# FFN block-scale computation moved from GpSimd to the Vector engine, with block maxima held in spare columns of the up-projection PSUM banks

A Trainium2 kernel in raw Bass, reviewed for correctness before it was run.

## The reference

~~~python
import numpy as np
import jax
import jax.numpy as jnp
def _softmax(x, axis=-1):
    return jax.nn.softmax(x, axis=axis)
def _gelu(x):
    return jax.nn.gelu(x, approximate=True)
def _silu(x):
    return jax.nn.silu(x)
def _sigmoid(x):
    return jax.nn.sigmoid(x)
def _layernorm(x, axis=-1, eps=1e-05):
    m = jnp.mean(x, axis=axis, keepdims=True)
    v = jnp.var(x, axis=axis, keepdims=True)
    return (x - m) / jnp.sqrt(v + eps)
def _scatter_add(tgt, idx, src, axis=0):
    return tgt.at[idx].add(src)
def _segment_sum(src, seg, n):
    return jax.ops.segment_sum(src, seg, n)
kernel_name = 'mk_hybrid_d1_jaxref_r8_807b40'
def setup_inputs(seed: int=0):
    np.random.seed(seed)
    _w = jnp.asarray
    def _L0_attn_a_setup():
        import jax, jax.numpy as jnp
        import numpy as np
        H = 16
        DH = 64
        M = 32
        ITERS = 6
        K = 13
        def moore_penrose_inverse(a, iters=ITERS):
            a_abs = jnp.abs(a)
            col = a_abs.sum(axis=-1)
            row = a_abs.sum(axis=-2)
            z = jnp.swapaxes(a, -1, -2) / (jnp.max(col) * jnp.max(row))
            I = jnp.eye(a.shape[-1], dtype=a.dtype)
            for _ in range(iters):
                az = a @ z
                z = 0.25 * z @ (13 * I - az @ (15 * I - az @ (7 * I - az)))
            return z
        key = jax.random.key(seed)
        k1, k2, k3, k4 = jax.random.split(key, 4)
        b, n, dim = (4, 512, 128)
        inner = H * DH
        x = jax.random.normal(k1, (b, n, dim), dtype=jnp.float32)
        w_qkv = jax.random.normal(k2, (dim, 3 * inner), dtype=jnp.float32) * 0.02
        w_conv = jax.random.normal(k3, (H, 1, K, 1), dtype=jnp.float32) * 0.1
        w_fc = jax.random.normal(k4, (inner, dim), dtype=jnp.float32) * 0.02
        b_fc = jnp.zeros((dim,), dtype=jnp.float32)
        return {'x': x, 'w_qkv': w_qkv, 'w_conv': w_conv, 'w_fc': w_fc, 'b_fc': b_fc}
    _L0_attn_a_in = _L0_attn_a_setup()
    def _L0_attn_b_setup():
        import jax, jax.numpy as jnp
        import numpy as np
        from jax import lax
        N_EMBD = 128
        N_HEAD = 16
        HEAD_DIM = N_EMBD // N_HEAD
        EPS = 1e-06
        B, T = (4, 256)
        def _feature_map(x):
            return jax.nn.elu(x) + 1.0
        key = jax.random.key(seed)
        ks = jax.random.split(key, 5)
        scale = 1.0 / np.sqrt(N_EMBD)
        return {'x': jax.random.normal(ks[0], (B, T, N_EMBD), jnp.float32), 'W_attn': jax.random.normal(ks[1], (N_EMBD, 3 * N_EMBD), jnp.float32) * scale, 'b_attn': jax.random.normal(ks[2], (3 * N_EMBD,), jnp.float32) * 0.01, 'W_proj': jax.random.normal(ks[3], (N_EMBD, N_EMBD), jnp.float32) * scale, 'b_proj': jax.random.normal(ks[4], (N_EMBD,), jnp.float32) * 0.01}
    _L0_attn_b_in = _L0_attn_b_setup()
    def _L0_ffn_setup():
        import jax, jax.numpy as jnp
        import numpy as np
        BLOCK = 16
        _GRID = jnp.array([0.0, 0.5, 1.0, 1.5, 2.0, 3.0, 4.0, 6.0], dtype=jnp.float32)
        _MID = jnp.array([0.25, 0.75, 1.25, 1.75, 2.5, 3.5, 5.0], dtype=jnp.float32)
        def fp4_quant_dequant(x):
            shape = x.shape
            xb = x.reshape(shape[:-1] + (shape[-1] // BLOCK, BLOCK))
            scale = jnp.max(jnp.abs(xb), axis=-1, keepdims=True) / 6.0
            scale = jnp.maximum(scale, jnp.float32(1e-12))
            xn = xb / scale
            idx = jnp.searchsorted(_MID, jnp.abs(xn))
            q = _GRID[idx] * jnp.sign(xn) * scale
            return q.reshape(shape)
        def fp4_linear(x, w):
            xq = fp4_quant_dequant(x)
            wq = fp4_quant_dequant(w)
            return jnp.einsum('bsk,nk->bsn', xq, wq)
        key = jax.random.key(seed)
        k1, k2, k3, k4 = jax.random.split(key, 4)
        H, I = (128, 352)
        x = jax.random.normal(k1, (4, 512, H), dtype=jnp.float32)
        w_gate = jax.random.normal(k2, (I, H), dtype=jnp.float32) * 0.02
        w_up = jax.random.normal(k3, (I, H), dtype=jnp.float32) * 0.02
        w_down = jax.random.normal(k4, (H, I), dtype=jnp.float32) * 0.02
        return {'x': x, 'w_gate': w_gate, 'w_up': w_up, 'w_down': w_down}
    _L0_ffn_in = _L0_ffn_setup()
    _d = {'L0_attn_a_x': _L0_attn_a_in['x'], 'L0_attn_a_w_qkv': _L0_attn_a_in['w_qkv'], 'L0_attn_a_w_conv': _L0_attn_a_in['w_conv'], 'L0_attn_a_w_fc': _L0_attn_a_in['w_fc'], 'L0_attn_a_b_fc': _L0_attn_a_in['b_fc'], 'L0_attn_b_W_attn': _L0_attn_b_in['W_attn'], 'L0_attn_b_b_attn': _L0_attn_b_in['b_attn'], 'L0_attn_b_W_proj': _L0_attn_b_in['W_proj'], 'L0_attn_b_b_proj': _L0_attn_b_in['b_proj'], 'L0_ffn_w_gate': _L0_ffn_in['w_gate'], 'L0_ffn_w_up': _L0_ffn_in['w_up'], 'L0_ffn_w_down': _L0_ffn_in['w_down']}
    _x0 = _d['L0_attn_a_x']
    _d['L0_attn_a_x'] = jax.random.normal(jax.random.fold_in(jax.random.key(seed), 1), (2, 2048, 128), dtype=_x0.dtype)
    del _x0
    return _d
def reference(L0_attn_a_x, L0_attn_a_w_qkv, L0_attn_a_w_conv, L0_attn_a_w_fc, L0_attn_a_b_fc, L0_attn_b_W_attn, L0_attn_b_b_attn, L0_attn_b_W_proj, L0_attn_b_b_proj, L0_ffn_w_gate, L0_ffn_w_up, L0_ffn_w_down):
    def _L0_attn_a_ref(x, w_qkv, w_conv, w_fc, b_fc):
        import jax, jax.numpy as jnp
        import numpy as np
        H = 16
        DH = 64
        M = 32
        ITERS = 6
        K = 13
        def moore_penrose_inverse(a, iters=ITERS):
            a_abs = jnp.abs(a)
            col = a_abs.sum(axis=-1)
            row = a_abs.sum(axis=-2)
            z = jnp.swapaxes(a, -1, -2) / (jnp.max(col) * jnp.max(row))
            I = jnp.eye(a.shape[-1], dtype=a.dtype)
            for _ in range(iters):
                az = a @ z
                z = 0.25 * z @ (13 * I - az @ (15 * I - az @ (7 * I - az)))
            return z
        b, n, dim = x.shape
        scale = DH ** (-0.5)
        qkv = x @ w_qkv
        q, k, v = jnp.split(qkv, 3, axis=-1)
        split_heads = lambda t: t.reshape(b, n, H, DH).transpose(0, 2, 1, 3)
        q, k, v = (split_heads(q) * scale, split_heads(k), split_heads(v))
        l = n // M
        q_l = q.reshape(b, H, M, l, DH).sum(axis=3) / l
        k_l = k.reshape(b, H, M, l, DH).sum(axis=3) / l
        sim1 = jnp.einsum('bhid,bhjd->bhij', q, k_l)
        sim2 = jnp.einsum('bhid,bhjd->bhij', q_l, k_l)
        sim3 = jnp.einsum('bhid,bhjd->bhij', q_l, k)
        attn1 = jax.nn.softmax(sim1, axis=-1)
        attn2 = jax.nn.softmax(sim2, axis=-1)
        attn3 = jax.nn.softmax(sim3, axis=-1)
        attn2_inv = moore_penrose_inverse(attn2)
        out = attn1 @ attn2_inv @ (attn3 @ v)
        res = jax.lax.conv_general_dilated(out, w_conv, window_strides=(1, 1), padding=((K // 2, K // 2), (0, 0)), feature_group_count=H, dimension_numbers=('NCHW', 'OIHW', 'NCHW'))
        out = out + res
        out = out.transpose(0, 2, 1, 3).reshape(b, n, H * DH)
        out = out @ w_fc + b_fc
        return out
    def _L0_attn_b_ref(x, W_attn, b_attn, W_proj, b_proj):
        import jax, jax.numpy as jnp
        import numpy as np
        from jax import lax
        N_EMBD = 128
        N_HEAD = 16
        HEAD_DIM = N_EMBD // N_HEAD
        EPS = 1e-06
        B, T = (4, 256)
        def _feature_map(x):
            return jax.nn.elu(x) + 1.0
        Bb, Tt, C = x.shape
        qkv = x @ W_attn + b_attn
        q, k, v = jnp.split(qkv, 3, axis=-1)
        def to_heads(t):
            return t.reshape(Bb, Tt, N_HEAD, HEAD_DIM).transpose(1, 0, 2, 3)
        q = _feature_map(to_heads(q))
        k = _feature_map(to_heads(k))
        v = to_heads(v)
        def step(carry, inp):
            kv, ksum = carry
            qt, kt, vt = inp
            kv = kv + kt[..., :, None] * vt[..., None, :]
            ksum = ksum + kt
            num = jnp.einsum('bhi,bhij->bhj', qt, kv)
            den = jnp.einsum('bhi,bhi->bh', qt, ksum)[..., None] + EPS
            return ((kv, ksum), num / den)
        init = (jnp.zeros((Bb, N_HEAD, HEAD_DIM, HEAD_DIM), x.dtype), jnp.zeros((Bb, N_HEAD, HEAD_DIM), x.dtype))
        _, y = lax.scan(step, init, (q, k, v))
        y = y.transpose(1, 0, 2, 3).reshape(Bb, Tt, C)
        return y @ W_proj + b_proj
    def _L0_ffn_ref(x, w_gate, w_up, w_down):
        import jax, jax.numpy as jnp
        import numpy as np
        BLOCK = 16
        _GRID = jnp.array([0.0, 0.5, 1.0, 1.5, 2.0, 3.0, 4.0, 6.0], dtype=jnp.float32)
        _MID = jnp.array([0.25, 0.75, 1.25, 1.75, 2.5, 3.5, 5.0], dtype=jnp.float32)
        def fp4_quant_dequant(x):
            shape = x.shape
            xb = x.reshape(shape[:-1] + (shape[-1] // BLOCK, BLOCK))
            scale = jnp.max(jnp.abs(xb), axis=-1, keepdims=True) / 6.0
            scale = jnp.maximum(scale, jnp.float32(1e-12))
            xn = xb / scale
            idx = jnp.searchsorted(_MID, jnp.abs(xn))
            q = _GRID[idx] * jnp.sign(xn) * scale
            return q.reshape(shape)
        def fp4_linear(x, w):
            xq = fp4_quant_dequant(x)
            wq = fp4_quant_dequant(w)
            return jnp.einsum('bsk,nk->bsn', xq, wq)
        gate = fp4_linear(x, w_gate)
        y = fp4_linear(x, w_up)
        h = jax.nn.silu(gate) * y
        return fp4_linear(h, w_down)
    x = L0_attn_a_x
    x = x + _L0_attn_a_ref(_layernorm(x, axis=-1), L0_attn_a_w_qkv, L0_attn_a_w_conv, L0_attn_a_w_fc, L0_attn_a_b_fc)
    x = x + _L0_ffn_ref(_layernorm(x, axis=-1), L0_ffn_w_gate, L0_ffn_w_up, L0_ffn_w_down)
    x = x + _L0_attn_b_ref(_layernorm(x, axis=-1), L0_attn_b_W_attn, L0_attn_b_b_attn, L0_attn_b_W_proj, L0_attn_b_b_proj)
    x = x + _L0_ffn_ref(_layernorm(x, axis=-1), L0_ffn_w_gate, L0_ffn_w_up, L0_ffn_w_down)
    return x
_drawn_inputs = setup_inputs
def setup_inputs(seed=0):
    import zlib
    import numpy as np
    out = dict(_drawn_inputs(seed))
    spreads = {'L0_attn_a_b_fc': (0.0, 0.1)}
    factors = {'L0_attn_a_w_qkv': 8.0,
     'L0_attn_a_w_conv': 8.0,
     'L0_attn_a_w_fc': 8.0,
     'L0_attn_b_b_attn': 5.357,
     'L0_attn_b_b_proj': 5.565,
     'L0_ffn_w_gate': 2.859,
     'L0_ffn_w_up': 2.781,
     'L0_ffn_w_down': 2.786}
    for name, (base, spread) in spreads.items():
        noise = np.random.default_rng([zlib.crc32(name.encode()), seed]).standard_normal(out[name].shape)
        drawn = base * np.exp(spread * noise) if base else spread * noise
        out[name] = jnp.asarray(drawn.astype(out[name].dtype))
    for name, factor in factors.items():
        out[name] = (out[name] * factor).astype(out[name].dtype)
    return out
~~~

## The kernel before

This version passed the check below.

Parts that the change does not touch are left out, as marked.

~~~python
from contextlib import ExitStack
import concourse.bass as bass
from concourse import mybir
F32 = mybir.dt.float32
BF16 = mybir.dt.bfloat16
ALU = mybir.AluOpType
ACT = mybir.ActivationFunctionType
AX = mybir.AxisListType.X
P = 128
B, N = 2, 2048
NT = N // P
TILES = B * NT
H, DH, M = 16, 64, 32
SEG = N // M
HM = H * M
KW = 13
HALO = KW // 2
WO = 114
WI = WO + 2 * HALO
NW = 3
GRP = NW * WO
NG = -(-N // GRP)
NPAD = NG * GRP + 2 * HALO
HG = 4
U = HG * B
CH = H * DH // P
ITERS = 6
F = 352
FK = (P, P, F - 2 * P)
BLK = 16
PN = TILES // 2
QN = TILES // 4
FILL = 4
HB, D = 16, 8
QD = 4
QW = QD * P
RG = 4
HR = HB // RG
VW = D + HR * D
RND = 4194304.0
RND_MIN = RND * (1.0 + 2.0 ** -7)
GATE_BANK, X_BANK, T_BANK, OUT_BANK = 0, 7, 5, 5
FRONT_A, FRONT_B, SCORE_BANK, STATE_BANK, NUM_BANK = 7, 0, 1, 5, 6
ATT_FILL = {13: -4, 19: -3, 25: -2, 31: -1}
LIN_FILL = {27: -4, 28: -3, 29: -2, 31: -1}
TIE = 1.0 - 2.0 ** -23
SQ = (RND / 6.0) ** 0.5
def build(nc, x_d, wqkv_d, wqkvT_d, band_d, wfc_d, bfc_d, wattn_d, battn_d, wproj_d, bproj_d,
          wg_d, wu_d, wd_d, eye_d, scaled_eye_d, tri_d, blockmask_d, headones_d, rowhead_d, valid_d, centre_d, out_d):
    with ExitStack() as ctx:
        def sb(name, shape, dt=F32):
            return ctx.enter_context(nc.sbuf_tensor(name, shape, dt))
        class Signals(dict):
            def __missing__(self, name):
                self[name] = ctx.enter_context(nc.semaphore(name))
# ... lines 56 to 60 left out
        X = sb("X", [P, TILES, P])
# ... lines 62 to 72 left out
        AT = arena[:, :].rearrange("p (g n) -> p g n", g=HG)
        XN = part(TILES * P).rearrange("p (t c) -> p t c", c=P)
# ... lines 75 to 79 left out
        XNT = xnt[:, :].rearrange("p (b n) -> p b n", b=B)
# ... lines 81 to 122 left out
        NWT = 6 * P + F
# ... lines 124 to 127 left out
        offset = sb("offset", [P, NWT], BF16)
        blk = sb("blk", [P, 3, NWT // BLK])
        xoff = sb("xoff", [P, QD * P], BF16)
        hoff = [sb("hoff0", [P, 2 * F], BF16), sb("hoff1", [P, 2 * F], BF16)]
        xblk = sb("xblk", [P, 3, QD * P // BLK])
        hblk = [sb("hblk0", [P, 3, 2 * F // BLK]), sb("hblk1", [P, 3, 2 * F // BLK])]
        wattn = sb("wattn", [P, 3 * P])
        bias_v = sb("bias_v", [P, P])
# ... lines 136 to 140 left out
        headones = sb("headones", [P, HB])
        rowhead = sb("rowhead", [P, HR])
        one = sb("one", [P, 1])
        used[0] = 0
        xb = part(QW).rearrange("p (k c) -> p k c", c=P)
        xbT, eq, ek, qk = (part(QW) for _ in range(4))
        phq, phk, kcum, qn = ([part(QW) for _ in range(2)] for _ in range(4))
        pk = [part(QW).rearrange("p (k c) -> p k c", c=P) for _ in range(2)]
        masked = [part(HB * P).rearrange("p (h t) -> p h t", t=P) for _ in range(2)]
        raw = part(2 * QW)
        den, rden = (part(QD * HB).rearrange("p (k h) -> p k h", h=HB) for _ in range(2))
        rdenB = part(QW)
        state, ynT = ([part(P) for _ in range(2)] for _ in range(2))
        qbd = [t[:, :].rearrange("p (h t) -> p h t", t=QW) for t in (wqkv, sb("qbd1", [P, HR * QW]))]
        vbd = [t[:, 0:QD * HB * VW].rearrange("p (k n) -> p k n", k=QD) for t in (early0, early1)]
        ps = ctx.enter_context(nc.psum_tensor("ps", [P, 8, 512], F32))
        psf = ps[:, :, :].rearrange("p a b -> p (a b)")
        def banks(k, n, width):
            return psf[:, k * 512:(k + n) * 512].rearrange("p (u n) -> p u n", n=width)
        def ffn_tiles(p, n):
            return p * TILES + n
        def ffn_pairs(p, n):
            return p * PN + n
        def ffn_quads(p, n):
            return p * QN + n
        def x_bank(q):
            return T_BANK if q > 0 else GATE_BANK
        def up_banks(r):
            return ps[:, 1 + 2 * (r % 2):3 + 2 * (r % 2), 0:F]
        def lin_states(n):
            return n - n // NT if n > 0 else 0
        block = ctx.enter_context(nc.Block())
        @block.sync
        def _(sp):
            xv = x_d.rearrange("b (t p) c -> p (b t) c", p=P)
            for q in range(TILES // QD):
                sp.dma_start(X[:, q * QD:(q + 1) * QD, :], xv[:, q * QD:(q + 1) * QD, :]).then_inc(s[f"x_loaded{q}"], 16)
            sp.wait_ge(s["wn_zeroed"], 1)
            for j, w in enumerate((wg_d, wu_d)):
                sp.dma_start(wn[:, 3 * j * P:(3 * j + 2) * P].rearrange("p (c n) -> p c n", n=P),
                             w[0:2 * P, :].rearrange("(c p) n -> p c n", p=P)).then_inc(s["ffn_loaded"], 16)
                sp.dma_start(wn[0:FK[2], (3 * j + 2) * P:(3 * j + 3) * P], w[2 * P:F, :]).then_inc(s["ffn_loaded"], 16)
            sp.dma_start(wn[:, 6 * P:NWT], wd_d).then_inc(s["ffn_loaded"], 16)
            for t, d in ((eye, eye_d), (kI, scaled_eye_d), (valid, valid_d), (tri, tri_d), (blockmask, blockmask_d),
                         (headones, headones_d), (rowhead, rowhead_d),
                         (centre, centre_d)):
                sp.dma_start(t[tuple(slice(None) for _ in t.shape)], d).then_inc(s["consts_loaded"], 16)
            sp.dma_start(wqkv[:, :], wqkv_d[:, 0:2 * H * DH]).then_inc(s["a_loaded"], 16)
            sp.dma_start(wqkvT, wqkvT_d.rearrange("(c p) n -> p c n", p=P)).then_inc(s["a_loaded"], 16)
            sp.dma_start(wfc[:, :, :], wfc_d.rearrange("(c p) n -> p c n", p=P)).then_inc(s["a_loaded"], 16)
            sp.dma_start(bfc[:, :], bfc_d.rearrange("(a n) -> a n", a=1).to_broadcast([P, P])).then_inc(s["a_loaded"], 16)
            sp.dma_start(band[:, :, :], band_d).then_inc(s["a_loaded"], 16)
            sp.dma_start(wattn[:, :], wattn_d).then_inc(s["b_loaded"], 16)
            for k in range(2):
                sp.dma_start(bias_qk[:, k:k + 1], battn_d[k * P:(k + 1) * P].rearrange("(p a) -> p a", a=1)).then_inc(s["b_loaded"], 16)
            sp.dma_start(bias_v[:, :], battn_d[2 * P:3 * P].rearrange("(a n) -> a n", a=1).to_broadcast([P, P])).then_inc(s["b_loaded"], 16)
            sp.dma_start(wproj[:, :], wproj_d).then_inc(s["b_loaded"], 16)
            sp.dma_start(bproj[:, :], bproj_d.rearrange("(a n) -> a n", a=1).to_broadcast([P, P])).then_inc(s["b_loaded"], 16)
            ov = out_d.rearrange("b (t p) c -> p (b t) c", p=P)
            for k in range(QN):
                sp.wait_ge(s["f_x_done"], ffn_pairs(1, 2 * k + 2))
                sp.dma_start(ov[:, QD * k:QD * (k + 1), :], X[:, QD * k:QD * (k + 1), :]).then_inc(s["stored"], 16)
            sp.wait_ge(s["stored"], 16 * QN)
        @block.gpsimd
        def _(g):
            tt = nc.gpsimd.tensor_tensor
            def blocks(t):
                return t.rearrange("p (k j) -> p k j", j=BLK)
            def ffn(p):
                def scales(name, b, n):
                    g.wait_ge(s[name + "_absmax"], n)
                    nc.gpsimd.tensor_scalar(out=b[:, 2, :], in0=b[:, 0, :], scalar1=1.0 / 6.0, scalar2=1e-12, op0=ALU.mult,
                                            op1=ALU.max).then_inc(s[name + "_scale"], 1)
                def quantise_x(q):
                    n = ffn_quads(p, q)
                    g.wait_ge(s["fx_moved"], n + 1)
                    need(g, "fx_quant", n)
                    tt(out=xgrid, in0=xmoved, in1=xoff[:, :], op=ALU.subtract).then_inc(s["fx_grid"], 1)
                    g.wait_ge(s["fx_grid"], n + 1)
                    need(g, "fx_T", n)
                    tt(out=blocks(xquant.rearrange("p k c -> p (k c)")), in0=blocks(xgrid),
                       in1=xblk[:, 2, :].unsqueeze(2).broadcast_to([P, QD * P // BLK, BLK]), op=ALU.mult).then_inc(s["fx_quant"], 1)
                def quantise_h(r):
                    n, k = ffn_pairs(p, r), r % 2
                    g.wait_ge(s["fh_moved"], n + 1)
                    need(g, "fh_quant", n)
                    tt(out=hgrid, in0=hmoved[k], in1=hoff[k][:, :], op=ALU.subtract).then_inc(s["fh_grid"], 1)
                    g.wait_ge(s["fh_grid"], n + 1)
                    need(g, "fh_T", n - 1)
                    tt(out=blocks(hquant[k].rearrange("p k n -> p (k n)")), in0=blocks(hgrid),
                       in1=hblk[k][:, 2, :].unsqueeze(2).broadcast_to([P, 2 * F // BLK, BLK]), op=ALU.mult).then_inc(s["fh_quant"], 1)
                def residual(r):
                    g.wait_ge(s["f_down_copied"], ffn_pairs(p, r + 1))
                    tt(out=X[:, 2 * r:2 * r + 2, :], in0=X[:, 2 * r:2 * r + 2, :], in1=down[r % 2],
                       op=ALU.add).then_inc(s["f_x_done"], 1)
                def step(r):
                    q = (r + FILL) // 2
                    if r % 2 == 0 and q < QN:
                        need(g, "fx_quant", ffn_quads(p, q))
                        scales("fx", xblk, ffn_quads(p, q + 1))
                    if 0 <= r < PN:
                        need(g, "fh_quant", ffn_pairs(p, r - 1))
                        scales("fh", hblk[r % 2], ffn_pairs(p, r + 1))
                    if 0 <= r - 1 < PN:
                        quantise_h(r - 1)
                    if r % 2 and q < QN:
                        quantise_x(q)
                    if p == 0 and 0 <= r - 3 < PN:
                        residual(r - 3)
                    if p == 0 and r >= 6 and r % 2 == 0:
                        layernorm_moments(2, (r - 6) // 2)
                return step
            g.memset(wn, 0.0).then_inc(s["wn_zeroed"], 1)
            for b in range(B):
                g.memset(XNT[:, b, 0:HALO], 0.0)
                g.memset(XNT[:, b, HALO + N:NPAD], 0.0)
            for k, c in enumerate((1e-5, -0.5, -1.0, RND * 4.0 / 3.0)):
                g.memset(lnc[:, k:k + 1], c)
            g.memset(ones[:, :], 1.0)
            g.memset(qbd_in, 0.0)
            g.memset(kbd_in, 0.0)
            g.memset(a_bd, 0.0)
            g.memset(one[:, :], 1.0).then_inc(s["filled"], 1)
            g.wait_ge(s["filled"], 1)
            def layernorm_moments(p, q):
                g.wait_ge(s["stats_done"], p * TILES + (q + 1) * QD)
                tiles = slice(q * QD, (q + 1) * QD)
                def const(k):
                    return lnc[:, k:k + 1].broadcast_to([P, QD])
                steps = ((0, mv[:, tiles, 1], const(0), ALU.add), (1, ln[:, 0, tiles], const(1), ALU.pow),
                         (2, mv[:, tiles, 0], const(2), ALU.mult), (3, ln[:, 2, tiles], ln[:, 1, tiles], ALU.mult))
                for k, (o, i0, i1, op) in enumerate(steps):
                    if k in (1, 3):
# ... lines 274 to 279 left out
            g.wait_ge(s["w_grid"], 1)
            tt(out=blocks(wq), in0=blocks(wn), in1=blk[:, 2, :].unsqueeze(2).broadcast_to([P, NWT // BLK, BLK]),
               op=ALU.mult).then_inc(s["w_quant"], 1)
            g.wait_ge(s["a_loaded"], 16 * 5)
            g.wait_ge(s["consts_loaded"], 16 * 8)
            tt(out=band[:, :, :], in0=band[:, :, :], in1=centre[:, :].unsqueeze(1).broadcast_to([WI, H, WO]),
               op=ALU.add).then_inc(s["band_done"], 1)
            g.wait_ge(s["xn_done"], TILES)
            tt(out=X[:, :, :], in0=X[:, :, :], in1=bfc[:, :].unsqueeze(1).broadcast_to([P, TILES, P]),
               op=ALU.add).then_inc(s["bfc_added"], 1)
            for k, name in enumerate(("mh_done", "w3_done")):
# ... lines 291 to 293 left out
            def lin_norm(q):
                g.wait_ge(s["moment_step"], 2 * TILES + (q + 1) * QD)
                need(g, "lin_xT_done", q)
                for k in range(QD):
                    t = q * QD + k
                    last = nc.gpsimd.tensor_scalar(out=xb[:, k, :], in0=X[:, t, :], scalar1=rstd[:, t:t + 1],
                                                   scalar2=shift[:, t:t + 1], op0=ALU.mult, op1=ALU.add)
                last.then_inc(s["lin_xb_done"], 1)
                g.wait_ge(s["lin_xb_done"], q + 1)
                tt(out=X[:, q * QD:(q + 1) * QD, :], in0=X[:, q * QD:(q + 1) * QD, :],
                   in1=bproj[:, :].unsqueeze(1).broadcast_to([P, QD, P]), op=ALU.add).then_inc(s["lin_bias_added"], 1)
            def lin_cap(q, t, ready, done):
                g.wait_ge(s[ready], q + 1)
                nc.gpsimd.tensor_scalar(out=t, in0=t, scalar1=1.0, scalar2=0.0, op0=ALU.min, op1=ALU.max).then_inc(s[done], 1)
            def lin_qk(q):
                g.wait_ge(s["lin_kcum_done"], q + 1)
                need(g, "lin_den_done", q)
                tt(out=qk, in0=phq[q % 2], in1=kcum[q % 2], op=ALU.mult).then_inc(s["lin_qk_done"], 1)
            def lin_select(n):
                g.wait_ge(s["lin_raw_copied"], n + 1)
# ... lines 314 to 356 left out
        def _(a):
# ... lines 358 to 455 left out
            def ffn(p):
# ... lines 457 to 492 left out
                def offset_h(r):
                    n = ffn_pairs(p, r)
                    a.wait_ge(s["fh_ratio"], n + 1)
                    need(a, "fh_grid", n - 1)
                    act(hoff[r % 2][:, :].rearrange("p (k n) -> p k n", k=2), up_banks(r), ACT.Abs, scale=RND).then_inc(s["fh_abs"], 1)
                def step(r):
                    q = (r + FILL) // 2
# ... lines 500 to 562 left out
            for n in range(TILES):
# ... lines 564 to 576 left out
                if n in LIN_FILL:
                    if LIN_FILL[n] == -FILL:
                        a.wait_ge(s["lin_qn_done"], QN)
                    step1(LIN_FILL[n])
            for r in range(PN + 3):
                step1(r)
        @block.vector
        def _(v):
# ... lines 585 to 590 left out
            def normalise_quad(q):
                v.wait_ge(s["moment_step"], (q + 1) * QD)
                for t in range(q * QD, (q + 1) * QD):
                    ts(out=XN[:, t, :], in0=X[:, t, :], scalar1=rstd[:, t:t + 1], scalar2=shift[:, t:t + 1],
                       op0=ALU.mult, op1=ALU.add).then_inc(s["xn_done"], 1)
            for q in range(TILES // QD):
                v.wait_ge(s[f"x_loaded{q}"], 16)
# ... lines 598 to 603 left out
            def by_block(t):
                return t.rearrange("p (k j) -> p k j", j=BLK)
            reduce(out=blk[:, 0, :], in_=by_block(wn), axis=AX, op=ALU.max, apply_absolute_value=True).then_inc(s["w_chain"], 1)
            v.wait_ge(s["w_chain"], 1)
            ts(out=blk[:, 2, :], in0=blk[:, 0, :], scalar1=1.0 / 6.0, scalar2=1e-12, op0=ALU.mult,
               op1=ALU.max).then_inc(s["w_chain"], 1)
            v.wait_ge(s["w_chain"], 2)
            recip(out=blk[:, 1, :], in_=blk[:, 2, :]).then_inc(s["w_chain"], 1)
            v.wait_ge(s["w_chain"], 3)
            stt(out=by_block(kv), in0=by_block(wn), scalar=TIE, in1=blk[:, 1, :].unsqueeze(2).broadcast_to([P, NWT // BLK, BLK]),
                op0=ALU.mult, op1=ALU.mult).then_inc(s["w_chain"], 1)
            v.wait_ge(s["w_abs"], 1)
            ts(out=offset[:, :], in0=offset[:, :], scalar1=RND_MIN, scalar2=None, op0=ALU.max).then_inc(s["w_chain"], 1)
            v.wait_ge(s["w_chain"], 5)
            tt(out=prod, in0=kv, in1=offset[:, :], op=ALU.add).then_inc(s["w_chain"], 1)
            for b in range(B):
                v.wait_ge(s["xnT_copied"], NT // 4 * (b + 1))
                reduce(out=xl[:, b, :], in_=XNT[:, b, HALO:HALO + N].rearrange("p (m l) -> p m l", l=SEG),
                       axis=AX, op=ALU.add).then_inc(s["landmark_sums"], 1)
            v.wait_ge(s["sim2_done"], 1)
            for c in range(4):
# ... lines 625 to 627 left out
            v.wait_ge(s["sim2_copied"], 1)
            reduce(out=a2s[:, 0, :], in_=a2[:, :, :], axis=AX, op=ALU.max).then_inc(s["a2_chain"], 1)
            v.wait_ge(s["a2_chain"], 1)
            tt(out=a2[:, :, :], in0=a2[:, :, :], in1=a2s[:, 0, :].unsqueeze(2).broadcast_to([P, U, M]),
               op=ALU.subtract).then_inc(s["a2_shifted"], 1)
            v.wait_ge(s["a2_exp"], 1)
            reduce(out=a2s[:, 1, :], in_=a2[:, :, :], axis=AX, op=ALU.add).then_inc(s["a2_chain"], 1)
            v.wait_ge(s["a2_chain"], 2)
            recip(out=a2s[:, 2, :], in_=a2s[:, 1, :]).then_inc(s["a2_chain"], 1)
            v.wait_ge(s["a2_chain"], 3)
            tt(out=a2[:, :, :], in0=a2[:, :, :], in1=a2s[:, 2, :].unsqueeze(2).broadcast_to([P, U, M]),
               op=ALU.mult).then_inc(s["a2_chain"], 1)
            v.wait_ge(s["a2_chain"], 4)
            v.wait_ge(s["filled"], 1)
            for c in range(4):
                last = copy(out=a_bd[32 * c:32 * c + 32, :, 32 * c:32 * c + 32], in_=a2[32 * c:32 * c + 32, :, :])
            last.then_inc(s["abd_done"], 1)
            reduce(out=a2s[:, 3, :], in_=a2[:, :, :], axis=AX, op=ALU.add).then_inc(s["a2_chain"], 1)
            v.wait_ge(s["a2_chain"], 5)
            reduce(out=small[:, 0:1], in_=a2s[:, 3, :], axis=AX, op=ALU.max).then_inc(s["a2_chain"], 1)
            v.wait_ge(s["aT_copied"], 1)
            reduce(out=a2s[:, 4, :], in_=aT_bd, axis=AX, op=ALU.add).then_inc(s["a2_chain"], 1)
            v.wait_ge(s["a2_chain"], 7)
            reduce(out=small[:, 1:2], in_=a2s[:, 4, :], axis=AX, op=ALU.max).then_inc(s["sums_done"], 1)
            v.wait_ge(s["sums_rows_done"], 1)
            reduce(out=row[:, 0:2], in_=ps[0:1, 6, 0:2 * P].rearrange("p (k n) -> p k n", n=P), axis=AX,
                   op=ALU.max).then_inc(s["a2_chain"], 1)
            v.wait_ge(s["a2_chain"], 8)
            tt(out=row[:, 2:3], in0=row[:, 0:1], in1=row[:, 1:2], op=ALU.mult).then_inc(s["a2_chain"], 1)
            v.wait_ge(s["a2_chain"], 9)
            recip(out=row[:, 3:4], in_=row[:, 2:3]).then_inc(s["norm_done"], 1)
# ... lines 659 to 661 left out
            ts(out=z, in0=aT_bd, scalar1=small[:, 2:3], scalar2=None, op0=ALU.mult)
            ts(out=zT[:, :, :], in0=a_bd, scalar1=small[:, 2:3], scalar2=None, op0=ALU.mult).then_inc(s["z0_done"], 1)
            with v.Fori(0, ITERS) as i:
                for hf in range(2):
# ... lines 666 to 668 left out
                for stage, done in ((1, "U_done"), (2, "V_done")):
                    for hf in range(2):
                        v.wait_ge(s[done], 2 * i + hf + 1)
                        tt(out=t1[:, 4 * hf:4 * hf + 4, :], in0=kI[:, stage, :].unsqueeze(1).broadcast_to([P, 4, P]),
                           in1=banks(4 + hf, 1, P), op=ALU.subtract).then_inc(s[f"poly{stage}"], 1)
                for hf in range(2):
                    v.wait_ge(s["zT_done"], 2 * i + hf + 1)
                    ts(out=zT[:, 4 * hf:4 * hf + 4, :], in0=banks(6 + hf, 1, P), scalar1=0.25, scalar2=None,
                       op0=ALU.mult).then_inc(s["zT_copied"], 1)
            def att3_max(n, b):
                v.wait_ge(s["s3_done"], n + 1)
                reduce(out=m3[:, 0, b:b + 1], in_=psf[:, 0:N], axis=AX, op=ALU.max, negate=True).then_inc(s["s3_max"], 1)
            def att3_copies(n, b):
                for k in (0, 2):
                    v.wait_ge(s["p3T_done"], 4 * n + k + 1)
                    ts(out=P3T[:, 4 * k:4 * k + 4, :], in0=banks(4, 1, P), scalar1=1.0, scalar2=None,
                       op0=ALU.mult).then_inc(s["p3T_copied_dve"], 1)
                v.wait_ge(s["s3_exp"], n + 1)
                recip(out=m3[:, 2, b:b + 1], in_=m3[:, 1, b:b + 1]).then_inc(s["s3_recip"], 1)
# ... lines 688 to 696 left out
            def att1(n, i):
                v.wait_ge(s["s1_done"], n + 1)
                reduce(out=r1[:, 0, :], in_=psf[0:WI, 0:NW * HM].rearrange("p (k m) -> p k m", m=M), axis=AX,
                       op=ALU.max).then_inc(s["s1_max"], 1)
                v.wait_ge(s["s1_max"], n + 1)
                def heads(t):
                    return t.rearrange("p (h m) -> p h m", m=M)
                def spread(k, w):
                    return r1[:, k, w * H:(w + 1) * H].unsqueeze(2).broadcast_to([WI, H, M])
                for w in range(NW):
                    tt(out=heads(S1v[:, w, :]), in0=heads(ps[0:WI, w, :]), in1=spread(0, w),
                       op=ALU.subtract).then_inc(s["s1_shifted"], 1)
                for w in range(NW):
                    v.wait_ge(s["s1_exp"], NW * n + w + 1)
                    reduce(out=r1[:, 1, w * H:(w + 1) * H], in_=heads(S1v[:, w, :]), axis=AX,
                           op=ALU.add).then_inc(s["s1_sum"], 1)
                v.wait_ge(s["s1_sum"], NW * n + NW)
                recip(out=r1[:, 2, :], in_=r1[:, 1, :]).then_inc(s["s1_recip"], 1)
                v.wait_ge(s["s1_recip"], n + 1)
                tt(out=r1[:, 3, :].rearrange("p (w h) -> p w h", h=H),
                   in0=r1[:, 2, :].rearrange("p (w h) -> p w h", h=H),
                   in1=valid[:, bass.ds(i * NW, NW)].unsqueeze(2).broadcast_to([WI, NW, H]),
                   op=ALU.mult).then_inc(s["s1_scale"], 1)
                v.wait_ge(s["s1_scale"], n + 1)
                need(v, "conv_done", n)
                for w in range(NW):
                    tt(out=heads(A1v[:, w, :]), in0=heads(S1v[:, w, :]), in1=spread(3, w),
                       op=ALU.mult).then_inc(s["a1_done"], 1)
            for b in range(B):
                att1(b * NG, 0)
                with v.Fori(1, NG) as i:
                    att1(i + b * NG, i)
            def att_out(n):
                v.wait_ge(s["att_out_done"], n + 1)
                tt(out=X[:, n, :], in0=ps[:, OUT_BANK + n % 2, 0:P], in1=X[:, n, :], op=ALU.add).then_inc(s["att_x_done"], 1)
            def ffn(p):
                def pair(t):
                    return t.rearrange("p (k n) -> p k n", k=2)
                def blocks(t):
                    return t.rearrange("p k (b j) -> p k b j", j=BLK)
                def inverse(name, b, n):
                    v.wait_ge(s[name + "_scale"], n + 1)
                    recip(out=b[:, 1, :], in_=b[:, 2, :]).then_inc(s[name + "_inverse"], 1)
                def x_blocks():
                    return ps[:, X_BANK:X_BANK + 1, :]
                def absmax_x(q):
                    n = ffn_quads(p, q)
                    v.wait_ge(s["fx_norm"], n + 1)
                    reduce(out=xblk[:, 0, :].unsqueeze(1), in_=blocks(x_blocks()), axis=AX, op=ALU.max,
                           apply_absolute_value=True).then_inc(s["fx_absmax"], 1)
                def ratio_x(q):
                    n = ffn_quads(p, q)
                    inverse("fx", xblk, n)
                    v.wait_ge(s["fx_inverse"], n + 1)
                    stt(out=blocks(x_blocks()), in0=blocks(x_blocks()), scalar=TIE,
                        in1=xblk[:, 1, :].unsqueeze(1).unsqueeze(3).broadcast_to([P, 1, QD * P // BLK, BLK]), op0=ALU.mult,
                        op1=ALU.mult).then_inc(s["fx_ratio"], 1)
                def clamp(name, off, n):
                    v.wait_ge(s[name + "_abs"], n + 1)
                    ts(out=off[:, :], in0=off[:, :], scalar1=RND_MIN, scalar2=None, op0=ALU.max).then_inc(s[name + "_offset"], 1)
                def move_x(q):
                    n = ffn_quads(p, q)
                    clamp("fx", xoff, n)
                    v.wait_ge(s["fx_offset"], n + 1)
                    need(v, "fx_grid", n)
                    tt(out=xmoved, in0=ps[:, X_BANK, :], in1=xoff[:, :], op=ALU.add).then_inc(s["fx_moved"], 1)
                def gated(t):
                    n = ffn_tiles(p, t)
                    v.wait_ge(s["f_silu"], n + 1)
                    v.wait_ge(s["f_up"], n + 1)
                    up = up_banks(t // 2)[:, t % 2, :]
                    tt(out=up, in0=up, in1=sil[t % 2], op=ALU.mult).then_inc(s["f_h"], 1)
                def absmax_h(r):
                    v.wait_ge(s["f_h"], ffn_tiles(p, 2 * r + 2))
                    reduce(out=pair(hblk[r % 2][:, 0, :]), in_=blocks(up_banks(r)), axis=AX, op=ALU.max,
                           apply_absolute_value=True).then_inc(s["fh_absmax"], 1)
                def ratio_h(r):
                    n = ffn_pairs(p, r)
                    v.wait_ge(s["fh_inverse"], n + 1)
                    stt(out=blocks(up_banks(r)), in0=blocks(up_banks(r)), scalar=TIE,
                        in1=pair(hblk[r % 2][:, 1, :]).unsqueeze(3).broadcast_to([P, 2, F // BLK, BLK]), op0=ALU.mult,
                        op1=ALU.mult).then_inc(s["fh_ratio"], 1)
                def move_h(r):
                    n = ffn_pairs(p, r)
                    clamp("fh", hoff[r % 2], n)
                    v.wait_ge(s["fh_offset"], n + 1)
                    need(v, "fh_grid", n - 1)
                    tt(out=pair(hmoved[r % 2]), in0=up_banks(r), in1=pair(hoff[r % 2][:, :]), op=ALU.add).then_inc(s["fh_moved"], 1)
                def residual(r):
                    v.wait_ge(s["f_down"], ffn_pairs(p, r + 1))
                    tt(out=X[:, 2 * r:2 * r + 2, :], in0=ps[:, T_BANK + 1, 0:2 * P].rearrange("p (k c) -> p k c", k=2),
                       in1=X[:, 2 * r:2 * r + 2, :], op=ALU.add).then_inc(s["f_x_done"], 1)
                def step(r):
                    q = (r + FILL) // 2
                    if 0 <= r < PN:
                        gated(2 * r)
                        gated(2 * r + 1)
                        absmax_h(r)
                    if r % 2 == 0 and q < QN:
                        absmax_x(q)
                    if r % 2 and q < QN:
                        move_x(q)
                    if p == 1 and 0 <= r - 2 < PN:
                        residual(r - 2)
                    if 0 <= r < PN:
                        inverse("fh", hblk[r % 2], ffn_pairs(p, r))
                        ratio_h(r)
                    if r % 2 == 0 and q < QN:
                        ratio_x(q)
                    if p == 0 and 0 <= r - 4 < PN:
                        v.wait_ge(s["f_x_done"], ffn_pairs(p, r - 3))
                        tile_stats(2, 2 * r - 8)
                        tile_stats(2, 2 * r - 7)
                    if 0 <= r < PN:
                        move_h(r)
                return step
            step0, step1 = ffn(0), ffn(1)
            def lin_phi(q):
                v.wait_ge(s["lin_eq_capped"], q + 1)
                need(v, "lin_qk_done", q - 1)
                stt(out=phq[q % 2], in0=ps[:, FRONT_B, :], scalar=bias_qk[:, 2:3], in1=eq, op0=ALU.add,
                    op1=ALU.max).then_inc(s["lin_phq_done"], 1)
                v.wait_ge(s["lin_ek_capped"], q + 1)
                need(v, "lin_s23_done", (q - 1) * QD)
                stt(out=phk[q % 2], in0=ps[:, FRONT_A, :], scalar=bias_qk[:, 3:4], in1=ek, op0=ALU.add,
                    op1=ALU.max).then_inc(s["lin_phk_done"], 1)
            def lin_scan(q):
                v.wait_ge(s["lin_phk_done"], q + 1)
                need(v, "lin_qk_done", q - 1)
                fresh = q % (NT // QD) == 0
                if not fresh:
                    v.wait_ge(s["lin_kcum_done"], q)
                nc.vector.tensor_tensor_scan(out=kcum[q % 2], data0=one[:, 0:1].broadcast_to([P, QW]), data1=phk[q % 2],
                                             initial=0.0 if fresh else kcum[1 - q % 2][:, QW - 1:QW], op0=ALU.mult,
                                             op1=ALU.add).then_inc(s["lin_kcum_done"], 1)
            def lin_v(q):
# ... lines 833 to 835 left out
                tt(out=vbd[q % 2].rearrange("p k (h w) -> p k h w", w=VW)[:, :, :, 0:D],
                   in0=ps[:, FRONT_B, :].rearrange("p (k h j) -> p k h j", k=QD, j=D),
                   in1=bias_v[:, :].rearrange("p (h j) -> p h j", j=D).unsqueeze(1).broadcast_to([P, QD, HB, D]),
                   op=ALU.add).then_inc(s["lin_v_copied"], 1)
            def lin_den(q):
                v.wait_ge(s["lin_den_done"], q + 1)
                ts(out=den, in0=ps[:, FRONT_B, 0:QD * HB].rearrange("p (k h) -> p k h", h=HB), scalar1=1e-6, scalar2=None,
                   op0=ALU.add).then_inc(s["lin_den_copied"], 1)
                v.wait_ge(s["lin_den_copied"], q + 1)
                need(v, "lin_rden_spread", q)
                recip(out=rden, in_=den).then_inc(s["lin_rden_done"], 1)
            def lin_qbd(q):
                v.wait_ge(s["lin_rdenT_done"], q + 1)
                need(v, "lin_num_done", (q - 1) * QD)
                tt(out=qn[q % 2], in0=ps[:, FRONT_A, :], in1=phq[q % 2], op=ALU.mult).then_inc(s["lin_qn_done"], 1)
                v.wait_ge(s["lin_qn_done"], q + 1)
                for h in range(HR):
                    last = ts(out=qbd[q % 2][:, h, :], in0=qn[q % 2], scalar1=rowhead[:, h:h + 1], scalar2=None, op0=ALU.mult)
                last.then_inc(s["lin_qbd_done"], 1)
            def lin_mask(n):
                v.wait_ge(s["lin_s01_done"], n + 1)
                need(v, "lin_num_done", n - 1)
                tt(out=masked[n % 2][:, 0:8, :], in0=psf[:, SCORE_BANK * QW:(SCORE_BANK + 2) * QW].rearrange("p (h t) -> p h t", t=P),
                   in1=tri[:, :].unsqueeze(1).broadcast_to([P, 8, P]), op=ALU.mult).then_inc(s["lin_masked_dve"], 1)
            def lin_state(n):
                v.wait_ge(s["lin_state_added"], lin_states(n + 1))
                need(v, "lin_num_done", n)
                tt(out=state[(n + 1) % 2], in0=ps[:, STATE_BANK, 0:P], in1=blockmask[:, :], op=ALU.mult).then_inc(s["lin_state_copied"], 1)
            def lin_out(n):
                v.wait_ge(s["lin_proj_done"], n + 1)
# ... lines 866 to 871 left out
            v.wait_ge(s["vbd_zeroed"], 2)
            ts(out=bias_qk[:, 2:4], in0=bias_qk[:, 0:2], scalar1=1.0, scalar2=None, op0=ALU.add).then_inc(s["lin_bias_qk"], 1)
            v.wait_ge(s["lin_bias_qk"], 1)
            v.wait_ge(s["bfc_added"], 1)
# ... lines 876 to 922 left out
        def _(pe):
# ... lines 924 to 1086 left out
            def ffn(p):
                def x_transposes(q, r):
                    n = ffn_quads(p, q)
                    pe.wait_ge(s["fx_quant"], n + 1)
                    need(pe, "fh_T_copied", 2 * ffn_pairs(p, min(max(r - 1, 0), PN)))
                    for k in range(QD):
                        last = tp(ps[:, x_bank(q), k * P:(k + 1) * P], xquant[:, k, :], eye[:, :])
                    last.then_inc(s["fx_T"], 1)
                def gate_up(t):
                    n, r = ffn_tiles(p, t), t // 2
                    pe.wait_ge(s["fx_T_copied"], ffn_quads(p, t // QD + 1))
                    need(pe, "f_silu", n)
                    x = xT[t // QD % 2][:, t % QD, :]
                    mm(ps[:, GATE_BANK, 0:F], x, wguT[:, 0:F], start=True, stop=True).then_inc(s["f_gate"], 1)
                    need(pe, "fh_moved", ffn_pairs(p, max(r - 1, 0)))
                    mm(up_banks(r)[:, t % 2, :], x, wguT[:, F:2 * F], start=True, stop=True).then_inc(s["f_up"], 1)
                def h_transposes(r):
                    n = ffn_pairs(p, r)
                    pe.wait_ge(s["fh_quant"], n + 1)
                    need(pe, "fx_T_copied", ffn_quads(p, min((r + 5) // 2, QN)))
                    need(pe, "fh_T_copied", 2 * n)
# ... lines 1108 to 1210 left out
            for r in range(PN + 3):
# ... lines 1212 to 1214 left out
                if r == 13:
                    pe.wait_ge(s["fx_moved"], ffn_quads(0, QN))
                    lin_transposes(0)
                if r == 14:
# ... lines 1219 to 1224 left out
                if r == 17:
                    lin_rdenT(0)
            pe.wait_ge(s["fh_moved"], ffn_pairs(0, PN))
            lin_scores(0)
            lin_transposes(1)
            pe.wait_ge(s["f_down_copied"], PN)
            for n in range(TILES):
                q, phase = (n + 1) // QD + 1, (n + 1) % QD
# ... lines 1233 to 1255 left out
_OUT = (B, N, P)
def kernel(**inputs):
# ... lines 1258 to 1271 left out
    rowhead = np.tile(np.kron(np.eye(HR), np.ones((D, 1))), (RG, 1))
# ... lines 1273 to 1284 left out
    args = {f"{k}_d": nc.dram_tensor(f"in_{k}", a.shape, mybir.dt.from_np(a.dtype), kind="ExternalInput").ap()
            for k, a in arrays.items()}
    out = nc.dram_tensor("out", _OUT, F32, kind="ExternalOutput").ap()
# ... lines 1288 to 1291 left out
~~~

## The change

The FP4 block scale (absmax / 6, floored at 1e-12) is computed on the Vector engine directly after the absmax, so the scale and reciprocal no longer make a round trip through GpSimd. The block maxima go into columns 352 and up of the up-projection banks, which the 352-wide matmul outputs leave unused. During the prefill steps, when those banks may belong to another phase, the x maxima stay in `xblk[:, 0, :]`. GpSimd keeps only the quantisation, the residual and the layernorm moments.

~~~diff
--- before.py
+++ after.py
@@ -164,10 +164,10 @@
         def ffn_quads(p, n):
             return p * QN + n
         def x_bank(q):
             return T_BANK if q > 0 else GATE_BANK
-        def up_banks(r):
-            return ps[:, 1 + 2 * (r % 2):3 + 2 * (r % 2), 0:F]
+        def up_banks(r, start=0, width=F):
+            return ps[:, 1 + 2 * (r % 2):3 + 2 * (r % 2), start:start + width]
         def lin_states(n):
             return n - n // NT if n > 0 else 0
         block = ctx.enter_context(nc.Block())
         @block.sync
@@ -206,12 +206,8 @@
             tt = nc.gpsimd.tensor_tensor
             def blocks(t):
                 return t.rearrange("p (k j) -> p k j", j=BLK)
             def ffn(p):
-                def scales(name, b, n):
-                    g.wait_ge(s[name + "_absmax"], n)
-                    nc.gpsimd.tensor_scalar(out=b[:, 2, :], in0=b[:, 0, :], scalar1=1.0 / 6.0, scalar2=1e-12, op0=ALU.mult,
-                                            op1=ALU.max).then_inc(s[name + "_scale"], 1)
                 def quantise_x(q):
                     n = ffn_quads(p, q)
                     g.wait_ge(s["fx_moved"], n + 1)
                     need(g, "fx_quant", n)
@@ -234,14 +230,8 @@
                     tt(out=X[:, 2 * r:2 * r + 2, :], in0=X[:, 2 * r:2 * r + 2, :], in1=down[r % 2],
                        op=ALU.add).then_inc(s["f_x_done"], 1)
                 def step(r):
                     q = (r + FILL) // 2
-                    if r % 2 == 0 and q < QN:
-                        need(g, "fx_quant", ffn_quads(p, q))
-                        scales("fx", xblk, ffn_quads(p, q + 1))
-                    if 0 <= r < PN:
-                        need(g, "fh_quant", ffn_pairs(p, r - 1))
-                        scales("fh", hblk[r % 2], ffn_pairs(p, r + 1))
                     if 0 <= r - 1 < PN:
                         quantise_h(r - 1)
                     if r % 2 and q < QN:
                         quantise_x(q)
@@ -733,21 +723,30 @@
                 def pair(t):
                     return t.rearrange("p (k n) -> p k n", k=2)
                 def blocks(t):
                     return t.rearrange("p k (b j) -> p k b j", j=BLK)
-                def inverse(name, b, n):
+                def inverse(name, b, largest, n, free):
+                    v.wait_ge(s[name + "_absmax"], n + 1)
+                    need(v, name + "_quant", free)
+                    ts(out=b[:, 2, :], in0=largest, scalar1=1.0 / 6.0, scalar2=1e-12, op0=ALU.mult,
+                       op1=ALU.max).then_inc(s[name + "_scale"], 1)
                     v.wait_ge(s[name + "_scale"], n + 1)
                     recip(out=b[:, 1, :], in_=b[:, 2, :]).then_inc(s[name + "_inverse"], 1)
+                def largest_x(q):
+                    r = 2 * q - FILL
+                    return up_banks(r, F, QD * P // BLK)[:, 1, :] if r >= 0 else xblk[:, 0, :]
+                def largest_h(r):
+                    return up_banks(r, F, 2 * F // BLK)[:, 0, :]
                 def x_blocks():
                     return ps[:, X_BANK:X_BANK + 1, :]
                 def absmax_x(q):
                     n = ffn_quads(p, q)
                     v.wait_ge(s["fx_norm"], n + 1)
-                    reduce(out=xblk[:, 0, :].unsqueeze(1), in_=blocks(x_blocks()), axis=AX, op=ALU.max,
+                    reduce(out=largest_x(q).unsqueeze(1), in_=blocks(x_blocks()), axis=AX, op=ALU.max,
                            apply_absolute_value=True).then_inc(s["fx_absmax"], 1)
                 def ratio_x(q):
                     n = ffn_quads(p, q)
-                    inverse("fx", xblk, n)
+                    inverse("fx", xblk, largest_x(q), n, n)
                     v.wait_ge(s["fx_inverse"], n + 1)
                     stt(out=blocks(x_blocks()), in0=blocks(x_blocks()), scalar=TIE,
                         in1=xblk[:, 1, :].unsqueeze(1).unsqueeze(3).broadcast_to([P, 1, QD * P // BLK, BLK]), op0=ALU.mult,
                         op1=ALU.mult).then_inc(s["fx_ratio"], 1)
@@ -767,9 +766,9 @@
                     up = up_banks(t // 2)[:, t % 2, :]
                     tt(out=up, in0=up, in1=sil[t % 2], op=ALU.mult).then_inc(s["f_h"], 1)
                 def absmax_h(r):
                     v.wait_ge(s["f_h"], ffn_tiles(p, 2 * r + 2))
-                    reduce(out=pair(hblk[r % 2][:, 0, :]), in_=blocks(up_banks(r)), axis=AX, op=ALU.max,
+                    reduce(out=pair(largest_h(r)), in_=blocks(up_banks(r)), axis=AX, op=ALU.max,
                            apply_absolute_value=True).then_inc(s["fh_absmax"], 1)
                 def ratio_h(r):
                     n = ffn_pairs(p, r)
                     v.wait_ge(s["fh_inverse"], n + 1)
@@ -798,9 +797,9 @@
                         move_x(q)
                     if p == 1 and 0 <= r - 2 < PN:
                         residual(r - 2)
                     if 0 <= r < PN:
-                        inverse("fh", hblk[r % 2], ffn_pairs(p, r))
+                        inverse("fh", hblk[r % 2], largest_h(r), ffn_pairs(p, r), ffn_pairs(p, r - 1))
                         ratio_h(r)
                     if r % 2 == 0 and q < QN:
                         ratio_x(q)
                     if p == 0 and 0 <= r - 4 < PN:
~~~

## The check

The check is the build for the chip, then a run in the instruction-level simulator with its race detector on. The run must end, and the outputs must be finite and agree with the reference within bounds. The ways it can end:

A. it passes
B. a data race: two accesses to the same memory (SBUF, PSUM or DRAM) that nothing orders, a PSUM bank conflict among them
C. a semaphore race: a wait that different increments can meet, or an increment or clear that is not ordered with a wait and can change what the wait sees
D. deadlock or hang: instructions wait on each other for ever, whether the build finds the cycle, the simulator stops, or the run times out
E. NaN or inf turns up in an output or on the way
F. wrong values: finite, but they differ from the reference by more than the check allows
G. a read of memory that was never written or still holds another tile's data, or an access out of bounds
H. the build refuses the kernel: no space, an operand or instruction that the hardware rules do not allow, or a check of the builder such as low-precision accumulation
I. the chip stops the program with an error

## The review, before the run

**Least trusted place: bank 2 in even steps.** For q >= 2, `largest_x(q)` has r = 2q-4, which is even. So `up_banks(r, F, 32)[:, 1, :]` is bank 2, columns 352..383.

The Vector order in an even step is `absmax_h`, `absmax_x`, `inverse("fh")`, `ratio_h(r)`, `ratio_x(q)`, `move_h(r)`. `ratio_h` raises `fh_ratio`. ScalarE's `offset_h(r)` waits for that (`a.wait_ge(s["fh_ratio"], n + 1)`) and then reads `up_banks(r)`, which is banks 1 and 2, columns 0..351, on all partitions.

Meanwhile Vector goes straight into `ratio_x(q)`. Its first instruction is now `ts(out=b[:, 2, :], in0=largest, ...)`, a read of bank 2. Vector does not wait for `fh_abs` until `clamp` inside `move_h(r)`, which comes later.

ScalarE could be ordered behind this read only if it ran `offset_x(q)` before `offset_h(r)`. The ScalarE step body is not shown. That order is unlikely, because `ratio_x` sits between `ratio_h` and `move_h` to fill the wait for `offset_h`.

The columns are disjoint and both accesses are reads. The Trainium skill's page "PSUM — Partial Sum Buffer" says that ScalarE and VectorE on one bank and quadrant collide even read against read and at disjoint columns. Before the change the scale went through SBUF `xblk` and `ratio_x` touched only bank 7, so the overlap is new. It first arises at p = 0, r = 0, q = 2, and recurs for q = 2..7 in both FFN passes.

**Other bank accesses.**
- `largest_h(r)` is bank 1 or 3, columns 352..395. It is written after `f_h` for both tiles and read before `ratio_h`, so before ScalarE is released. Safe.
- `absmax_x` writes bank 2 after `absmax_h` has waited for both tiles of pair r. At that point PE works in banks 3 and 4. Safe.
- PE reuses the pair's banks only after `need(pe, "fh_moved", ffn_pairs(p, max(r - 1, 0)))`. For pair r+2 this means `move_h(r)` is done, which is after every new read. Safe.
- `start=True` clears the written bits of the whole bank but not data, and it precedes the Vector writes. Vector reads do not depend on those bits.
- `lin_scores(0)` waits for `fh_moved` of all 16 pairs. Safe.
- For q = 0, 1 the maxima stay in SBUF, so in interleaved `step1(-4..-1)` the maxima do not touch score banks.

**Semaphores.**
- `fx_absmax`, `fx_scale` and `fx_inverse` each rise once per quad, and the `fh_*` ones once per pair. The new waits use n + 1, with n = `ffn_quads(p, q)` or `ffn_pairs(p, r)`. The counts match.
- Every same-engine read after write has a wait: reduce to `ts`, `ts` to `recip`, `recip` to `stt`.
- `xblk[:, 2, :]` is rewritten after `fx_quant >= n`, meaning `quantise_x(q-1)` is done. `hblk[r % 2][:, 2, :]` is rewritten after `fh_quant` reaches `ffn_pairs(p, r-1)`, meaning `quantise_h(r-2)` is done.
- GpSimd reads the scales after `fx_moved` or `fh_moved`. Vector raises these after its own scale wait, so visibility is transitive.

**Deadlock.** Vector step r needs `quantise_x(q-1)` and `quantise_h(r-2)`, both in GpSimd step r-1 and fed by Vector steps r-1 and r-2. The old GpSimd scale calls required the same, so no new cycle appears.

**Shapes and rules.** 512/16 = 32 and 704/16 = 44; 352 + 44 = 396 <= 512. `pair(largest_h(r))` is [P, 2, 22] and matches the reduced input. PSUM outputs are fp32, and each instruction has one PSUM tensor input. No column is read before it is written.

**Numerics.** The multiply by 1/6 and the maximum with 1e-12 are the same fp32 operations on another engine.

The residual doubt is whether the detector counts two reads of one bank, and where the hidden ScalarE step places `offset_x`.

A 0.31, B 0.60, C 0.01, D 0.02, E 0.01, F 0.02, G 0.01, H 0.01, I 0.01

Forecast: B

## The result

The version failed with a data race.

~~~text
PsumBankConflict: PSUM bank conflict (core 0): Activation READ(ps) and the earlier DVE READ(ps) both use PSUM bank 2, partitions 0-31, and nothing orders them: the earlier instruction is DVE instruction #468 and engine Activation is only synchronized with DVE instructions through #467. Two engines may not access one 2048-byte PSUM bank within the same 32-partition quadrant at the same time, reads included and whether or not their bytes overlap (here partitions 0-127 on DVE and 0-127 on Activation): the bank is one single-ported RAM per partition and the hardware does not arbitrate. On trn2 the NEFF runs to completion and NRT reports TRAINIUM_NC_ERROR_TYPE_PSUM_COLLISION (NRT_EXEC_COMPLETED_WITH_ERR, code 1004), a colliding read can return corrupted data and a colliding Activation or DVE write is mostly dropped; measured for every pairing of a PE write, an Activation read or write and a DVE read or write in one block, clean across quadrants and across banks. Order the two with a semaphore wait, or put them on different banks. (neuron-cc's scheduler fences such pairs, in a pass concourse does not run; Tile serializes the accesses to each PSUM bank.)
Prior Instruction I-2861 : DVE TensorScalarPtr wait:S[fx_quant]>=2 out=[dt.float32@xblk_set+64:[[96, 128], [1, 32]]] in=[dt.float32@ps_set+1376:[[4096, 128], [1, 32]], 0.16666666666666666, 0.000000000001] op0=AluOpType.mult reverse0=False op1=AluOpType.max reverse1=False apply_transpose=False is_tensor_scalar_addr=False is_scalar_tensor_tensor=False is_tensor_tensor_scan=False negate_second_output=False  update:S[fx_scale]++1
Current Instruction I-1259 : ACT Activation wait:S[fh_ratio]>=1 out=[dt.bfloat16@hoff0_set:[[704, 128], [1, 704]]] in=[dt.float32@ps_set+512:[[4096, 128], [512, 2], [1, 352]], 0, 4194304, 0] func=ActivationFunctionType.Abs  update:S[fh_abs]++1
~~~

## The repair

A later version passed the same check. Against the failing version:

~~~diff
--- before.py
+++ after.py
@@ -739,19 +739,18 @@
                 def x_blocks():
                     return ps[:, X_BANK:X_BANK + 1, :]
                 def absmax_x(q):
                     n = ffn_quads(p, q)
                     v.wait_ge(s["fx_norm"], n + 1)
                     reduce(out=largest_x(q).unsqueeze(1), in_=blocks(x_blocks()), axis=AX, op=ALU.max,
                            apply_absolute_value=True).then_inc(s["fx_absmax"], 1)
                 def ratio_x(q):
                     n = ffn_quads(p, q)
-                    inverse("fx", xblk, largest_x(q), n, n)
                     v.wait_ge(s["fx_inverse"], n + 1)
                     stt(out=blocks(x_blocks()), in0=blocks(x_blocks()), scalar=TIE,
                         in1=xblk[:, 1, :].unsqueeze(1).unsqueeze(3).broadcast_to([P, 1, QD * P // BLK, BLK]), op0=ALU.mult,
                         op1=ALU.mult).then_inc(s["fx_ratio"], 1)
                 def clamp(name, off, n):
                     v.wait_ge(s[name + "_abs"], n + 1)
                     ts(out=off[:, :], in0=off[:, :], scalar1=RND_MIN, scalar2=None, op0=ALU.max).then_inc(s[name + "_offset"], 1)
                 def move_x(q):
                     n = ffn_quads(p, q)
@@ -793,18 +792,21 @@
                         absmax_h(r)
                     if r % 2 == 0 and q < QN:
                         absmax_x(q)
                     if r % 2 and q < QN:
                         move_x(q)
                     if p == 1 and 0 <= r - 2 < PN:
                         residual(r - 2)
                     if 0 <= r < PN:
                         inverse("fh", hblk[r % 2], largest_h(r), ffn_pairs(p, r), ffn_pairs(p, r - 1))
+                    if r % 2 == 0 and q < QN:
+                        inverse("fx", xblk, largest_x(q), ffn_quads(p, q), ffn_quads(p, q))
+                    if 0 <= r < PN:
                         ratio_h(r)
                     if r % 2 == 0 and q < QN:
                         ratio_x(q)
                     if p == 0 and 0 <= r - 4 < PN:
                         v.wait_ge(s["f_x_done"], ffn_pairs(p, r - 3))
                         tile_stats(2, 2 * r - 8)
                         tile_stats(2, 2 * r - 7)
                     if 0 <= r < PN:
                         move_h(r)
~~~

## Which parts matter

Each of these was run through the same check:

- only the part of the repair at lines 748 to 748 (from `inverse("fx", xblk, largest_x(q), n, n)`) of the failing version: deadlocked ("DeadlockException: Deadlock detected! / simulate(): machine quiescent with 65 timeline(s) still parked — deadlock: /   core 0 I-1228: parked on SemWait { wait: SyncWait { sync_type: semaphore, id: 182, ant_name: Some("fx_ratio"), wait_mode: sem_ge_imm, wait_value: Some(1), wait_reg: None }, receive_overhead_ns: 8 }")
- only the part of the repair at lines 802 to 802 (from `ratio_h(r)`) of the failing version: failed with a data race ("RaceCondition: Single-core race (core 0) / WRITE(xblk) without proper synchronization with prior op READ(xblk) which is DVE instruction #395, but this WRITE is only synchronized with DVE instructions through #394. / Prior Instruction I-2710 : DVE Reciprocal wait:S[fx_scale]>=1 out=[dt.float32@xblk_set+32:[[96, 128], [1, 32]]] in=[dt.float32@xblk_set+64:[[96, 128], [1, 32]]]  update:S[fx_inverse]++1")

## Why

**The two accesses.** The tool names a DVE read at `ps_set+1376` over 32 columns. The arithmetic is 1376 = 2 × 512 + 352, so this is bank 2, columns 352 to 383. The multiplier 0.1666 and the update of `fx_scale` identify it as the `ts` in `inverse`, called as `inverse("fx", xblk, largest_x(q), n, n)`.

Its wait `S[fx_quant]>=2` is `need(v, name + "_quant", free)` with `free` = n = 2, hence p = 0 and q = 2. `r = 2 * q - FILL` then gives r = 0. `up_banks(0, F, 32)[:, 1, :]` takes the second bank of the pair, bank 2.

The other party is a ScalarE `Abs` that waits for `fh_ratio>=1`. It reads `ps_set+512` with a step of 512, count 2, width 352, which is banks 1 and 2. It writes `hoff0`. This is `offset_h(0)`.

**Why nothing orders them.** In the failing version's Vector `step`, `ratio_h(r)` stands before `ratio_x(q)`. The `stt` in `ratio_h(0)` raises `fh_ratio` to 1, and that releases `offset_h(0)`.

Vector then enters `ratio_x(2)`, whose first engine work is the `ts` that reads bank 2. The message agrees: Activation is synchronised through DVE #467, and the offending read is #468, the next one. Vector first waits for `fh_abs` in `clamp`, inside `move_h(0)`, which comes later.

Before the change the scale was computed on GpSimd from SBUF `xblk`, and `ratio_x` touched only bank 7 of PSUM. Holding the x maxima in the pair's own bank made a late Vector read of a bank already handed to ScalarE. The columns differ and both accesses are reads, but the checker works by bank and quadrant.

**The repair.** It moves the `inverse("fx", ...)` call from `ratio_x` to a place before `ratio_h(r)`. The bank 2 read is now earlier in Vector order than the `stt` that releases ScalarE.

The read has also completed by then. Inside `inverse`, the reciprocal waits on `v.wait_ge(s[name + "_scale"], n + 1)`, and `ratio_h` follows the reciprocal. So the repair orders the two accesses and does not merely silence the check. The extra `if 0 <= r < PN:` only splits the old guard so that the new call can stand between.

Both halves of the move are needed.

- **Deletion only.** `ratio_x(0)` waits on `fx_inverse` in its second line, and its `stt`, which raises `fx_ratio`, comes after that wait. Nothing raises `fx_inverse` any more, so the `stt` never issues. The printed waiter on `fx_ratio` >= 1 therefore stays parked. Its engine is not printed.
- **Addition only.** `inverse` runs twice per quad. For q = 0 the second call's `fx_absmax` wait is already met and its `ts` rewrites `xblk[:, 2, :]`. Nothing yet waits for the first call's reciprocal, which reads `xblk[:, 2, :]` and is the DVE #395 of the message. This stops while the x maxima are still in `xblk`, before any of them is put in bank 2, so it says nothing about the original fault.

**What the evidence does not settle.** The run stopped at the first conflict. The same overlap for q = 3 to 7 and in the second FFN pass follows from the code as far as it is printed (the ScalarE step body is left out) but was not run. Keeping the x maxima in `xblk[:, 0, :]` for every q would also remove the read (not run).

## On a chip

It can fail there too, if the two reads overlap in time. The Trainium skill's page "PSUM — Partial Sum Buffer" reports that ScalarE and VectorE reads of one bank and quadrant raise `PSUM_COLLISION` (status 1004) even at disjoint columns, and that colliding readers mostly get wrong data, so the x scale or `hoff0` could be corrupted. No chip run of this kernel is shown, so how often the two would meet is open.

## The review in hindsight

The review forecast B and named the exact pair: the `ts` of `inverse("fx")` in bank 2 against `offset_h(r)`, first at p = 0, r = 0, q = 2. The deciding step was to list the Vector calls of an even step in order. From there it asked which instruction raises `fh_ratio` and what Vector still reads in that bank afterwards.

Its flaw is the weight it left on A. It wrote "The residual doubt is whether the detector counts two reads of one bank", though the page it had cited settles read against read for the chip, and the check's own list names a PSUM bank conflict among the data races.

The other doubt, the hidden place of `offset_x`, was fair, since the ScalarE step body is left out. Its semaphore counts and its verdict on `largest_h` as safe fit the repaired version passing with those lines unchanged.

## What to carry to other kernels

When scratch data moves into spare columns of a PSUM bank, it takes on the ownership of the whole bank: every read or write of it must finish before the semaphore that hands the bank to another engine, or wait until that engine has handed the bank back. List each engine's instructions in order and look for accesses that come after the releasing increment, reads and disjoint columns included. If a producing step moves to an earlier place, move it whole: here, deleting the old call alone deadlocked, and adding the new one alone raced on `xblk`.
